# A change to a kernel

A Trainium2 kernel in Tile for eight cores. Each change is traced through the code before it is run; then its result is given, and at the end why.

## The inputs

From the reference program:

~~~python
kernel_name = 'mk_xattn_seq_d2_seqx_r2_630cf9'
~~~

The reference program's inputs, by name, type and shape, before any split over the cores:

~~~text
x: bfloat16 [32, 224, 512]
ctx_512: bfloat16 [32, 750, 256]
L0_xattn_Wq: bfloat16 [512, 512]
L0_xattn_bq: bfloat16 [512]
L0_xattn_Wk: bfloat16 [256, 512]
L0_xattn_bk: bfloat16 [512]
L0_xattn_Wv: bfloat16 [256, 512]
L0_xattn_bv: bfloat16 [512]
L0_xattn_gamma: bfloat16 [512]
L0_xattn_beta: bfloat16 [512]
L1_xattn_Wq: bfloat16 [512, 512]
L1_xattn_bq: bfloat16 [512]
L1_xattn_Wk: bfloat16 [256, 512]
L1_xattn_bk: bfloat16 [512]
L1_xattn_Wv: bfloat16 [256, 512]
L1_xattn_bv: bfloat16 [512]
L1_xattn_gamma: bfloat16 [512]
L1_xattn_beta: bfloat16 [512]
~~~

## The kernel

This version passes the check below.

~~~python
import math
import concourse.bass as bass
from concourse import mybir
from concourse.libnrt import (
    PhysicalAddress,
    get_dma_mask_from_physical,
    logical_to_physical_core_id,
)
from concourse.masks import make_identity
AF = mybir.ActivationFunctionType
ALU = mybir.AluOpType
BF = mybir.dt.bfloat16
F32 = mybir.dt.float32
PSUM = bass.MemoryType.PSUM
NB = 4
T = 224
TH = 112
M = 750
MP = 125
NJ = 6
E = 512
L = 256
SCALE = 1.0 / math.sqrt(E)
EPS = 1e-6
def input_shard_spec():
    b = (("core_a", "core_b", "hbm"), None, None)
    return {"x": b, "ctx_512": b}
def kernel(tc, ins, outs):
    nc = tc.nc
    out = outs[0]
    nc.scalar.preload_act_table_set("natural_log_exp_and_others")
    with (
        tc.tile_pool(name="const", bufs=1) as cp,
        tc.tile_pool(name="work", bufs=2) as wp,
        tc.tile_pool(name="ps", bufs=1, space=PSUM) as pp,
    ):
        wq, wk, wv, bkc, gb, bb = {}, {}, {}, {}, {}, {}
        W = {(l, n): ins[f"L{l}_xattn_{n}"][:] for l in (0, 1) for n in ("Wq", "Wk", "Wv", "bk", "bv", "gamma", "beta")}
        for l in (0, 1):
            wq[l] = cp.tile([128, 4, E], BF, name=f"wq{l}")
            wk[l] = cp.tile([128, 2, E], BF, name=f"wk{l}")
            wv[l] = cp.tile([128, 2, E], BF, name=f"wv{l}")
            bkc[l] = cp.tile([128, 4], BF, name=f"bkc{l}")
            gb[l] = cp.tile([TH, E], BF, name=f"gb{l}")
            bb[l] = cp.tile([TH, E], BF, name=f"bb{l}")
        gcol = cp.tile([128, 4], BF, name="gcol")
        xn = cp.tile([113, 2 * NB, E], BF, name="xn")
        yn = cp.tile([113, 2 * NB, E], BF, name="yn")
        cn = cp.tile([MP, NB, NJ, L], BF, name="cn")
        def load_w(l):
            nc.sync.dma_start(out=wk[l][:], in_=W[l, "Wk"].rearrange("(k p) e -> p k e", p=128))
            wqr = W[l, "Wq"].rearrange("(k p) e -> p k e", p=128)
            for k in range(0, 4, 2):
                nc.sync.dma_start(out=wq[l][:, k:k + 2, :], in_=wqr[:, k:k + 2, :])
            nc.sync.dma_start(out=bkc[l][:], in_=W[l, "bk"].rearrange("(k p) -> p k", p=128))
        def load_b(b):
            nc.sync.dma_start(out=xn[0:TH, 2 * b:2 * b + 2, :], in_=ins["x"][b].rearrange("(h p) e -> p h e", p=TH))
            nc.sync.dma_start(out=cn[:, b], in_=ins["ctx_512"][b].rearrange("(j p) l -> p j l", p=MP))
        with tc.manual_schedule(engines={mybir.EngineType.PE, mybir.EngineType.Activation, mybir.EngineType.DVE, mybir.EngineType.Pool}):
            wz = cp.tile([128, 512], BF, name="wz")
            nc.vector.memset(wz[:], 0.0)
            wps = pp.tile([128, 512], F32, name="tr", bufs=1)
            for _ in range(7):
                nc.tensor.matmul(wps[:], wz[:, 0:128], wz[:], start=True, stop=True)
            load_w(0)
            load_b(0)
            load_b(1)
            nc.sync.dma_start(out=wv[0][:], in_=W[0, "Wv"].rearrange("(k p) e -> p k e", p=128))
            nc.gpsimd.dma_start(out=xn[TH:113, :, :], in_=W[0, "bv"].unsqueeze(0).unsqueeze(0).to_broadcast([1, 2 * NB, E]))
            nc.gpsimd.dma_start(out=yn[TH:113, :, :], in_=W[1, "bv"].unsqueeze(0).unsqueeze(0).to_broadcast([1, 2 * NB, E]))
            nc.gpsimd.dma_start(out=gcol[:], in_=W[0, "gamma"].rearrange("(k p) -> p k", p=128))
            load_b(2)
            load_w(1)
            load_b(3)
            for l in (0, 1):
                if l == 1:
                    nc.sync.dma_start(out=wv[1][:], in_=W[1, "Wv"].rearrange("(k p) e -> p k e", p=128))
                nc.sync.dma_start(out=gb[l][:], in_=W[l, "gamma"].unsqueeze(0).to_broadcast([TH, E]))
                nc.sync.dma_start(out=bb[l][:], in_=W[l, "beta"].unsqueeze(0).to_broadcast([TH, E]))
            idn = cp.tile([128, 128], BF, name="idn")
            make_identity(nc, idn[:])
            ipat = cp.tile([113, 2, TH], BF, name="ipat")
            for h in range(2):
                nc.vector.tensor_copy(ipat[:, h, :], idn[0:113, 0:TH])
            ipat_fix = ipat
            epsc = cp.tile([128, 1], F32, name="epsc")
            nc.vector.memset(epsc[:], EPS)
            rz = [cp.tile([MP, NJ, 113], BF, name=f"rz{i}") for i in range(2)]
            for t in rz:
                nc.vector.memset(t[:], 0.0)
            ctxT = cp.tile([128, NB, 2, NJ, 128], BF, name="ctxT")
            xT = [cp.tile([128, 4, NB * T], BF, name=f"xT{l}") for l in (0, 1)]
            def tpose(dst, src, on_act):
                if on_act:
                    nc.scalar.activation(dst, src, AF.Copy)
                else:
                    nc.vector.tensor_copy(dst, src)
            A = [cp.tile([128, 4, L + 2], BF, name=f"A{l}") for l in (0, 1)]
            wT = {}
            gcolf = cp.tile([128, 4], F32, name="gcolf")
            banks = {"lg": 2, "qk": 1, "sp": 1, "pc": 1, "pr": 2, "tr": 1}
            def w_tk(l):
                wqT = wp.tile([128, 4, 4, 128], BF, name="wqT")
                wkT = wp.tile([128, 4, L + 1], BF, name="wkT")
                wT[l] = (wqT, wkT)
                tk = pp.tile([128, 4, L], BF, name="tr", bufs=1)
                for ft in range(4):
                    for lt in range(2):
                        nc.tensor.transpose(tk[:, ft, lt * 128:lt * 128 + 128], wk[l][:, lt, ft * 128:ft * 128 + 128], idn[:])
                def ev():
                    if l:
                        nc.vector.tensor_copy(wkT[:, :, 0:L], tk[:])
                    else:
                        nc.vector.tensor_copy(wkT[:, 0:2, 0:L], tk[:, 0:2, :])
                        nc.scalar.activation(wkT[:, 2:4, 0:L], tk[:, 2:4, :], AF.Copy)
                    if l:
                        evb()
                        nc.vector.tensor_copy(gcolf[:], gcol[:])
                def evb():
                    nc.vector.tensor_copy(wkT[:, :, L], bkc[l][:])
                return ev if l else (ev, evb)
            def w_tq(l, q, bank, on_act=False):
                wqT = wT[l][0]
                tq = pp.tile([128, 2, 4, 128], BF, name=bank, bufs=banks[bank])
                for i in range(2):
                    for ft in range(4):
                        et = 2 * q + i
                        nc.tensor.transpose(tq[:, i, ft, :], wq[l][:, et, ft * 128:ft * 128 + 128], idn[:])
                def ev():
                    if l:
                        tpose(wqT[:, 2 * q:2 * q + 2], tq[:], on_act)
                    else:
                        nc.vector.tensor_copy(wqT[:, 2 * q], tq[:, 0])
                        nc.scalar.activation(wqT[:, 2 * q + 1], tq[:, 1], AF.Copy)
                return ev
            def w_a(l, et, bank):
                wqT, wkT = wT[l]
                ap = pp.tile([128, 512], F32, name=bank, bufs=banks[bank])
                for ft in range(4):
                    nc.tensor.matmul(ap[:, 0:L + 1], wqT[:, et, ft, :], wkT[:, ft, :], start=(ft == 0), stop=(ft == 3))
                def ev():
                    if l == 0 and et % 2:
                        nc.vector.tensor_copy(A[l][:, et, 0:L + 1], ap[:, 0:L + 1])
                    elif l == 0:
                        nc.scalar.activation(A[l][:, et, 0:L + 1], ap[:, 0:L + 1], AF.Copy)
                    else:
                        nc.scalar.activation(A[l][:, et, 0:L + 1], ap[:, 0:L + 1], AF.Copy, scale=gcolf[:, et:et + 1])
                return ev
            def prep_x(b):
                t = pp.tile([128, 4, 2, TH], BF, name="tr", bufs=1)
                for h in range(2):
                    for et in range(4):
                        nc.tensor.transpose(t[:, et, h, :], xn[0:TH, 2 * b + h, et * 128:et * 128 + 128], idn[0:TH, 0:TH])
                return lambda: nc.vector.tensor_copy(xT[0][:, :, b * T:b * T + T], t[:].rearrange("p e h t -> p e (h t)"))
            def prep_c(b, lt, on_act, bank="tr"):
                t = pp.tile([128, 8, 128], BF, name=bank, bufs=banks[bank])
                for j in range(NJ):
                    nc.tensor.transpose(t[:, j, 0:MP], cn[:, b, j, lt * 128:lt * 128 + 128], idn[0:MP, 0:MP])
                return lambda: tpose(ctxT[:, b, lt, :, 0:MP], t[:, 0:NJ, 0:MP], on_act)
            class Step:
                def __init__(self, l, b):
                    self.l, self.b = l, b
                def q(self):
                    l, b = self.l, self.b
                    qk = pp.tile([128, 2, T], F32, name="qk", bufs=1)
                    for lt in range(2):
                        for et in range(4):
                            nc.tensor.matmul(qk[:, lt, :], A[l][:, et, lt * 128:lt * 128 + 128],
                                             xT[l][:, et, b * T:b * T + T], start=(et == 0), stop=(et == 3))
                    sp = pp.tile([128, 512], F32, name="sp", bufs=1)
                    for et in range(4):
                        nc.tensor.matmul(sp[:, 0:T], A[l][:, et, L:L + 1].to_broadcast([128, 128]), xT[l][:, et, b * T:b * T + T],
                                         start=(et == 0), stop=(et == 3))
                    self.qk_t, self.s_t = qk, sp
                def qev(self):
                    qk, sp = self.qk_t, self.s_t
                    self.qkT = wp.tile([128, 2, T], BF, name="qkT")
                    nc.scalar.activation(self.qkT[:], qk[:], AF.Copy)
                    self.sb = wp.tile([128, T], F32, name="sb")
                    nc.scalar.activation(self.sb[:], sp[:, 0:T], AF.Copy)
                    self.lo = wp.tile([MP, NJ, T], F32, name="lo")
                    self.nm = wp.tile([MP, NJ], F32, name="nm")
                    self.zs = wp.tile([MP, NJ], F32, name="zs")
                    self.P = wp.tile([MP, NJ, T], BF, name="P")
                    self.lg = {}
                def logits(self, jp):
                    lg = self.lg[jp] = pp.tile([MP, 2, 256], F32, name="lg", bufs=2)
                    for i in range(2):
                        j = 2 * jp + i
                        for lt in range(2):
                            nc.tensor.matmul(lg[:, i, 0:T], ctxT[:, self.b, lt, j, 0:MP], self.qkT[:, lt, :],
                                             start=(lt == 0), stop=(lt == 1))
                def ttr(self, j):
                    nc.vector.tensor_tensor_reduce(self.lo[:, j, :], self.lg[j // 2][:, j % 2, 0:T], self.sb[0:MP, :],
                                                   -SCALE, 3.0e38, op0=ALU.add, op1=ALU.min,
                                                   accum_out=self.nm[:, j:j + 1])
                def ex(self, j):
                    nc.scalar.activation(self.P[:, j, :], self.lo[:, j, :], AF.Exp, bias=self.nm[:, j:j + 1], scale=-1.0,
                                         accum_out=self.zs[:, j:j + 1])
                def rc(self, j0, j1):
                    if j0 == 0:
                        self.r = wp.tile([MP, NJ], F32, name="r")
                        self.rz = rz[self.b % 2]
                        self.cs_t = wp.tile([MP, NJ, L], BF, name="cs")
                    nc.vector.reciprocal(self.r[:, j0:j1], self.zs[:, j0:j1])
                def rzc(self):
                    nc.vector.tensor_copy(self.rz[:, :, TH], self.r[:])
                def cs(self, j, eng=nc.vector):
                    eng.tensor_scalar(self.cs_t[:, j, :], cn[:, self.b, j, :], self.r[:, j:j + 1], None, op0=ALU.mult)
                def p1(self, t0=0, t1=T, ident=False):
                    self.p1_t = pp.tile([128, 512], F32, name="sp" if t0 == 0 else "tr", bufs=1)
                    if t0 == 0:
                        self.lm = wp.tile([113, 2, TH], BF, name="lm")
                    for j in range(NJ):
                        nc.tensor.matmul(self.p1_t[0:113, t0:t1], self.rz[:, j, :], self.P[:, j, t0:t1],
                                         start=(j == 0), stop=(j == NJ - 1 and not ident))
                    if ident:
                        nc.tensor.matmul(self.p1_t[0:113, t0:t1], idn[0:TH, 0:113], idn[0:TH, 0:TH],
                                         start=False, stop=True)
                def lmev(self, t0=0, t1=T, on_act=False):
                    o, i = self.lm[:].rearrange("p h t -> p (h t)"), ipat[:].rearrange("p h t -> p (h t)")
                    if on_act:
                        nc.scalar.activation(o[:, t0:t1], self.p1_t[0:113, t0:t1], AF.Copy)
                    else:
                        nc.vector.tensor_tensor(o[:, t0:t1], self.p1_t[0:113, t0:t1], i[:, t0:t1], op=ALU.add)
                def pc(self, lt, js, t0=0, t1=T):
                    if not hasattr(self, "pc_t"):
                        self.pc_t = pp.tile([128, 2, T], F32, name="pc" if t0 == 0 else "qk", bufs=1)
                    if not hasattr(self, "pcT"):
                        self.pcT = wp.tile([128, 2, T], BF, name="pcT")
                    for j in js:
                        nc.tensor.matmul(self.pc_t[:, lt, t0:t1], self.cs_t[:, j, lt * 128:lt * 128 + 128],
                                         self.P[:, j, t0:t1], start=(j == 2 and (lt == 0 or t1 - t0 < T)),
                                         stop=(j == 5 and (lt == 1 or t1 - t0 < T)))
                def pcev(self, t0=0, t1=T):
                    nc.scalar.activation(self.pcT[:, :, t0:t1], self.pc_t[:, :, t0:t1], AF.Copy)
                def pr(self, h):
                    l, b = self.l, self.b
                    res = xn if l == 0 else yn
                    if h == 0:
                        self.st = wp.tile([TH, 2, 6], F32, name="st")
                        self.mv = wp.tile([TH, 2, 2], F32, name="mv")
                        self.rs_t = wp.tile([TH, 2], F32, name="rs")
                        self.nmr = wp.tile([TH, 2], F32, name="nmr")
                        self.n = wp.tile([TH, 2, E], BF, name="n")
                        self.prs = {}
                    pr = self.prs[h] = pp.tile([TH, E], F32, name="pr", bufs=2)
                    nc.tensor.matmul(pr[:], self.lm[:, h, :], res[:, 2 * b + h, :], start=True, stop=False)
                    for lt in range(2):
                        nc.tensor.matmul(pr[:], self.pcT[:, lt, h * TH:h * TH + TH], wv[l][:, lt, :],
                                         start=False, stop=(lt == 1))
                def bn(self, h):
                    nc.vector.bn_stats(self.st[:, h, :], self.prs[h][:])
                    nc.vector.bn_aggr(self.mv[:, h, :], self.st[:, h, :])
                def rs(self, h0=0, h1=2):
                    rs, mv = self.rs_t[:, h0:h1], self.mv[:, h0:h1]
                    nc.scalar.activation(rs, mv[:, :, 1], AF.Ln, bias=epsc[0:TH, :])
                    nc.scalar.activation(rs, rs, AF.Exp, scale=-0.5)
                def nmrc(self, h0=0, h1=2):
                    nc.vector.scalar_tensor_tensor(self.nmr[:, h0:h1], self.mv[:, h0:h1, 0], -1.0,
                                                   self.rs_t[:, h0:h1], op0=ALU.mult, op1=ALU.mult)
                def final1(self, h):
                    self.t = wp.tile([TH, E], BF, name="g")
                    for e in (slice(0, E // 2), slice(E // 2, E)):
                        nc.vector.scalar_tensor_tensor(self.t[:, e], self.prs[h][:, e], self.mv[:, h, 0:1],
                                                       gb[1][:, e], op0=ALU.subtract, op1=ALU.mult)
                def final2(self, h, e0, e1):
                    nc.vector.scalar_tensor_tensor(fin[self.b, h][:, e0:e1], self.t[:, e0:e1], self.rs_t[:, h:h + 1],
                                                   bb[1][:, e0:e1], op0=ALU.mult, op1=ALU.add)
                def norm(self, h):
                    nc.scalar.activation(self.n[:, h, :], self.prs[h][:], AF.Identity, bias=self.nmr[:, h:h + 1],
                                         scale=self.rs_t[:, h:h + 1])
                def ntr(self):
                    t = pp.tile([128, 4, 2, TH], BF, name="tr", bufs=1)
                    for h in range(2):
                        for et in range(4):
                            nc.tensor.transpose(t[:, et, h, :], self.n[:, h, et * 128:et * 128 + 128], idn[0:TH, 0:TH])
                    return lambda: nc.vector.tensor_copy(xT[1][:, :, self.b * T:self.b * T + T],
                                                         t[:].rearrange("p e h t -> p e (h t)"))
                def affine(self, h, eng):
                    g = wp.tile([TH, E], BF, name="g")
                    eng.tensor_tensor(g[:], self.n[:, h, :], gb[self.l][:], op=ALU.mult)
                    dst = yn[0:TH, 2 * self.b + h, :] if self.l == 0 else fin[self.b, h][:]
                    eng.tensor_tensor(dst, g[:], bb[self.l][:], op=ALU.add)
            pieces = {b: [(0, 0, E), (1, 0, E)] for b in range(NB)}
            pieces[NB - 1] = [(0, 0, E), (1, 0, E // 2), (1, E // 2, E)]
            recv = {(b, p): cp.tile([TH, 8, p[2] - p[1]], BF, name=f"recv{b}_{p[0]}_{p[1]}")
                    for b in range(NB) for p in pieces[b]}
            keys = list(recv)
            fin = {(b, h): cp.tile([TH, E], BF, name=f"fin{b}_{h}") for b in range(NB) for h in range(2)}
            def send(cc, b, pc):
                key = (b, pc)
                h, e0, e1 = pc
                src_t = fin[b, h][:, e0:e1]
                rv, sem = recv[key], cc.sems[keys.index(key)]
                for arm in tc.SwitchCoreId([mybir.EngineType.Pool, mybir.EngineType.SP], n=128):
                    me = arm.logical % 8
                    base = arm.logical - me
                    root = logical_to_physical_core_id(base, arm.node_id_4)
                    if me:
                        pa = PhysicalAddress.from_phys(root, node_id=arm.node_id_4)
                        cc.remote_dma(rv[:, me], src_t, remote_sem=sem, pid=pa.pnc,
                                      routing_id=pa.rid,
                                      dma_engine_mask=get_dma_mask_from_physical(arm.pa.phys, root))
                    else:
                        if key == keys[0]:
                            cc.wait_entry_barrier(synchronizes=[t[:] for t in recv.values()])
                        n_inc = 0
                        for k in range(1, 8):
                            src = logical_to_physical_core_id(base + k, arm.node_id_4)
                            n_inc += bin(get_dma_mask_from_physical(src, root)).count("1")
                        ov = out[:].rearrange("(r b) (h p) e -> p r b h e", b=NB, p=TH)
                        nc.sync.dma_start(out=ov[:, 0, b, h, e0:e1], in_=src_t)
                        cc.wait_inc(sem, n_inc, acquire=[rv[:]])
                        nc.sync.dma_start(out=ov[:, 1:8, b, h, e0:e1], in_=rv[:, 1:8])
            S = [Step(0, b) for b in range(NB)] + [Step(1, b) for b in range(NB)]
            ev_k = w_tk(0)
            ev_k[0]()
            ev0 = w_tq(0, 0, "pr")
            ev0()
            ev1 = w_tq(0, 1, "pr")
            ev1()
            ev_k[1]()
            ev = [w_a(0, 0, "qk"), w_a(0, 1, "pc")]
            ex0 = prep_x(0)
            for e in ev:
                e()
            ev = [w_a(0, 2, "lg"), w_a(0, 3, "lg")]
            ex0()
            for e in ev:
                e()
            ev = [prep_c(0, 0, False, "pr"), prep_c(0, 1, True, "pr")]
            S[0].q()
            for e in ev:
                e()
            S[0].qev()
            fill = {
                0: "x1 c10 c11 x2 c20 c21",
                1: "x3 tk tq0 tq1",
                2: "c30 c31 n0 a0,a1",
                3: "a2,a3 - n1",
                4: "- - n2",
                5: "- - n3",
            }
            def filler(w, k):
                bank = "pr" if k == 0 else "tr"
                if w[0] == "x":
                    return prep_x(int(w[1]))
                if w[0] == "c":
                    return prep_c(int(w[1]), int(w[2]), w == "c20", bank)
                if w[0] == "n":
                    return S[int(w[1])].ntr()
                if w == "tk":
                    return w_tk(1)
                if w[:2] == "tq":
                    return w_tq(1, int(w[2]), "tr")
                return w_a(1, int(w[1]), ("tr", "qk")[int(w[1]) % 2])
            with tc.collective(replica_groups=[list(range(8))], shared_outs=[t[:] for t in recv.values()],
                               sems=len(keys)) as cc:
                pend = []
                late = lambda: None
                for k in range(8):
                    nx = S[k]
                    pv = S[k - 1] if k >= 1 else None
                    qq = S[k + 1] if k + 1 < 8 else None
                    fl = fill.get(k, "").split()
                    def fpe():
                        w = fl.pop(0) if fl else "-"
                        if w != "-":
                            for u in w.split(","):
                                pend.append(filler(u, k))
                    def fev():
                        while pend:
                            pend.pop(0)()
                    if pv:
                        pv.lmev()
                    nx.logits(0)
                    nx.logits(1)
                    if not pv:
                        fpe()
                    for j in range(4):
                        if j == 2:
                            fev()
                        nx.ttr(j)
                        nx.ex(j)
                    nx.rc(0, 2)
                    nx.cs(0, nc.gpsimd)
                    nx.cs(1, nc.gpsimd)
                    late()
                    late = lambda: None
                    if pv:
                        pv.pr(0)
                    fpe()
                    nx.logits(2)
                    fev()
                    if k == 7:
                        pv.bn(0)
                        pv.rs(0, 1)
                    nx.ttr(4)
                    nx.ttr(5)
                    nx.ex(4)
                    nx.ex(5)
                    if k == 7:
                        pv.pr(1)
                        nx.rc(2, 4)
                        nx.cs(2)
                        nx.cs(3)
                        pv.final1(0)
                        nx.rc(4, 6)
                        nx.cs(4)
                        nx.cs(5)
                        nx.rzc()
                        pv.final2(0, 0, E)
                        send(cc, pv.b, pieces[pv.b][0])
                        warm = pp.tile([128, 512], F32, name="tr", bufs=1)
                        for _ in range(6):
                            nc.tensor.matmul(warm[:], wz[:, 0:128], wz[:], start=True, stop=True)
                        h0, h1 = (0, TH), (TH, T)
                        js = (2, 3, 0, 1, 4, 5)
                        pv.bn(1)
                        for lt in range(2):
                            nx.pc(lt, js, *h0)
                        nx.pcev(*h0)
                        nx.p1(*h0, ident=True)
                        nx.lmev(*h0, on_act=True)
                        pv.rs(1, 2)
                        pv.final1(1)
                        pv.final2(1, 0, E)
                        send(cc, pv.b, pieces[pv.b][1])
                        del nx.pc_t
                        nx.pc(0, js, *h1)
                        nx.pr(0)
                        nx.bn(0)
                        nx.pc(1, js, *h1)
                        nx.pcev(*h1)
                        nx.p1(*h1, ident=True)
                        nx.lmev(*h1, on_act=True)
                        nx.rs(0, 1)
                        nx.final1(0)
                        nx.final2(0, 0, E // 2)
                        nx.final2(0, E // 2, E)
                        send(cc, NB - 1, pieces[NB - 1][0])
                        nx.pr(1)
                        nx.bn(1)
                        nx.rs(1, 2)
                        nx.final1(1)
                        for p in pieces[NB - 1][1:]:
                            nx.final2(*p)
                            send(cc, NB - 1, p)
                        break
                    nx.rc(2, 4)
                    nx.cs(2)
                    nx.cs(3)
                    if pv:
                        pv.pr(1)
                    fpe()
                    fev()
                    if pv:
                        pv.bn(0)
                        pv.bn(1)
                    if qq:
                        qq.q()
                        qq.qev()
                    fpe()
                    split = pv and pv.l == 1
                    if split:
                        pv.rs(0, 1)
                        pv.nmrc(0, 1)
                    elif pv:
                        pv.rs()
                    nx.rc(4, 6)
                    nx.cs(4)
                    nx.cs(5)
                    nx.rzc()
                    if split:
                        pv.norm(0)
                        pv.rs(1, 2)
                    elif pv:
                        pv.nmrc()
                        pv.norm(0)
                    fev()
                    if split:
                        pv.affine(0, nc.vector)
                        pv.nmrc(1, 2)
                    for js in ((2, 3, 0, 1), (4, 5)):
                        for lt in range(2):
                            nx.pc(lt, js)
                    nx.pcev()
                    if pv:
                        pv.norm(1)
                    nx.p1()
                    fpe()
                    if not pv:
                        fev()
                        fpe()
                        fev()
                    assert not fl
                    if pv and pv.l == 1:
                        send(cc, pv.b, pieces[pv.b][0])
                        pv.affine(1, nc.gpsimd)
                        send(cc, pv.b, pieces[pv.b][1])
                    elif pv:
                        pv.affine(0, nc.gpsimd)
                        def late(pv=pv):
                            pv.affine(1, nc.gpsimd)
~~~

## The check

Each version is built for the chip and then run in the instruction-level simulator with its race detector on. The run must end, and the outputs must be finite and agree with the reference within bounds. A version can fail by a data race, a semaphore race, a deadlock, NaN or inf, wrong values, a read of memory that it has not written, or a refusal by the build. The simulator fills memory that was never written with NaN and refuses most reads of bytes that still belong to an earlier tile. Tile gives a tile its slot at its first write; tiles of one tag take their slots in the order in which the code first writes them, while other ready work may be reordered; a deadlock over slots is found when the kernel is built.

## Change 1, to the kernel above

~~~diff
--- before.py
+++ after.py
@@ -19,12 +19,13 @@
 MP = 125
 NJ = 6
 E = 512
+LS = 32
 L = 256
 SCALE = 1.0 / math.sqrt(E)
 EPS = 1e-6
 def input_shard_spec():
     b = (("core_a", "core_b", "hbm"), None, None)
-    return {"x": b, "ctx_512": b}
+    return {"x": b, "ctx_512": b, "L1_xattn_Wk": (("core_a", "core_b", "hbm"), None)}
 def kernel(tc, ins, outs):
     nc = tc.nc
     out = outs[0]
@@ -38,7 +39,7 @@
         W = {(l, n): ins[f"L{l}_xattn_{n}"][:] for l in (0, 1) for n in ("Wq", "Wk", "Wv", "bk", "bv", "gamma", "beta")}
         for l in (0, 1):
             wq[l] = cp.tile([128, 4, E], BF, name=f"wq{l}")
-            wk[l] = cp.tile([128, 2, E], BF, name=f"wk{l}")
+            wk[l] = cp.tile([128, 2, E] if l == 0 else [LS, E], BF, name=f"wk{l}")
             wv[l] = cp.tile([128, 2, E], BF, name=f"wv{l}")
             bkc[l] = cp.tile([128, 4], BF, name=f"bkc{l}")
             gb[l] = cp.tile([TH, E], BF, name=f"gb{l}")
@@ -48,7 +49,7 @@
         yn = cp.tile([113, 2 * NB, E], BF, name="yn")
         cn = cp.tile([MP, NB, NJ, L], BF, name="cn")
         def load_w(l):
-            nc.sync.dma_start(out=wk[l][:], in_=W[l, "Wk"].rearrange("(k p) e -> p k e", p=128))
+            nc.sync.dma_start(out=wk[l][:], in_=W[l, "Wk"].rearrange("(k p) e -> p k e", p=128) if l == 0 else W[l, "Wk"])
             wqr = W[l, "Wq"].rearrange("(k p) e -> p k e", p=128)
             for k in range(0, 4, 2):
                 nc.sync.dma_start(out=wq[l][:, k:k + 2, :], in_=wqr[:, k:k + 2, :])
@@ -95,29 +96,33 @@
                     nc.scalar.activation(dst, src, AF.Copy)
                 else:
                     nc.vector.tensor_copy(dst, src)
-            A = [cp.tile([128, 4, L + 2], BF, name=f"A{l}") for l in (0, 1)]
+            A0 = cp.tile([128, 4, L + 2], BF, name="A0")
+            a1own = cp.tile([128, 4, LS], BF, name="a1own")
+            a1s = cp.tile([128, 4, 2], BF, name="a1s")
+            a1all = cp.tile([128, 4, L], BF, name="a1all")
             wT = {}
-            gcolf = cp.tile([128, 4], F32, name="gcolf")
             banks = {"lg": 2, "qk": 1, "sp": 1, "pc": 1, "pr": 2, "tr": 1}
             def w_tk(l):
+                lw = (L, LS)[l]
                 wqT = wp.tile([128, 4, 4, 128], BF, name="wqT")
-                wkT = wp.tile([128, 4, L + 1], BF, name="wkT")
+                wkT = cp.tile([128, 4, lw + 1], BF, name=f"wkT{l}")
                 wT[l] = (wqT, wkT)
-                tk = pp.tile([128, 4, L], BF, name="tr", bufs=1)
+                tk = pp.tile([128, 4, lw], BF, name="tr", bufs=1)
                 for ft in range(4):
-                    for lt in range(2):
-                        nc.tensor.transpose(tk[:, ft, lt * 128:lt * 128 + 128], wk[l][:, lt, ft * 128:ft * 128 + 128], idn[:])
+                    for lt in range(2 - l):
+                        w = min(lw, 128)
+                        nc.tensor.transpose(tk[:, ft, lt * w:lt * w + w],
+                                            wk[l][:, lt, ft * 128:ft * 128 + 128] if l == 0 else wk[l][:, ft * 128:ft * 128 + 128],
+                                            idn[0:w, 0:w])
                 def ev():
                     if l:
-                        nc.vector.tensor_copy(wkT[:, :, 0:L], tk[:])
+                        nc.vector.tensor_copy(wkT[:, :, 0:lw], tk[:])
+                        evb()
                     else:
                         nc.vector.tensor_copy(wkT[:, 0:2, 0:L], tk[:, 0:2, :])
                         nc.scalar.activation(wkT[:, 2:4, 0:L], tk[:, 2:4, :], AF.Copy)
-                    if l:
-                        evb()
-                        nc.vector.tensor_copy(gcolf[:], gcol[:])
                 def evb():
-                    nc.vector.tensor_copy(wkT[:, :, L], bkc[l][:])
+                    nc.vector.tensor_copy(wkT[:, :, lw], bkc[l][:])
                 return ev if l else (ev, evb)
             def w_tq(l, q, bank, on_act=False):
                 wqT = wT[l][0]
@@ -133,19 +138,38 @@
                         nc.vector.tensor_copy(wqT[:, 2 * q], tq[:, 0])
                         nc.scalar.activation(wqT[:, 2 * q + 1], tq[:, 1], AF.Copy)
                 return ev
-            def w_a(l, et, bank):
-                wqT, wkT = wT[l]
+            def w_a(et, bank):
+                wqT, wkT = wT[0]
                 ap = pp.tile([128, 512], F32, name=bank, bufs=banks[bank])
                 for ft in range(4):
                     nc.tensor.matmul(ap[:, 0:L + 1], wqT[:, et, ft, :], wkT[:, ft, :], start=(ft == 0), stop=(ft == 3))
                 def ev():
-                    if l == 0 and et % 2:
-                        nc.vector.tensor_copy(A[l][:, et, 0:L + 1], ap[:, 0:L + 1])
-                    elif l == 0:
-                        nc.scalar.activation(A[l][:, et, 0:L + 1], ap[:, 0:L + 1], AF.Copy)
+                    if et % 2:
+                        nc.vector.tensor_copy(A0[:, et, 0:L + 1], ap[:, 0:L + 1])
                     else:
-                        nc.scalar.activation(A[l][:, et, 0:L + 1], ap[:, 0:L + 1], AF.Copy, scale=gcolf[:, et:et + 1])
+                        nc.scalar.activation(A0[:, et, 0:L + 1], ap[:, 0:L + 1], AF.Copy)
                 return ev
+            def w_a1(cc):
+                wqT, wkT = wT[1]
+                ap = pp.tile([128, 4, 64], F32, name="tr", bufs=1)
+                for et in range(4):
+                    for ft in range(4):
+                        nc.tensor.matmul(ap[:, et, 0:LS + 1], wqT[:, et, ft, :], wkT[:, ft, :],
+                                         start=(ft == 0), stop=(ft == 3))
+                def ev():
+                    g = gcol[:].unsqueeze(2)
+                    nc.vector.tensor_tensor(a1own[:], ap[:, :, 0:LS], g.to_broadcast([128, 4, LS]), op=ALU.mult)
+                    nc.vector.tensor_tensor(a1s[:, :, 0:1], ap[:, :, LS:LS + 1], g, op=ALU.mult)
+                    n = cc.remote_dma_broadcast_einops(a1all[:].rearrange("p t (r l) -> p t r l", r=8), a1own[:],
+                                                       remote_sem=cc.sems[len(keys)], repeat="R p t l -> S p t R l")
+                    cc.wait_inc(cc.sems[len(keys)], n, acquire=[a1all[:]])
+                return ev
+            def a_lhs(l, et, lt):
+                if l == 0:
+                    return A0[:, et, lt * 128:lt * 128 + 128]
+                return a1all[:, et, lt * 128:lt * 128 + 128]
+            def a_col(l, et):
+                return (A0[:, et, L:L + 1] if l == 0 else a1s[:, et, 0:1]).to_broadcast([128, 128])
             def prep_x(b):
                 t = pp.tile([128, 4, 2, TH], BF, name="tr", bufs=1)
                 for h in range(2):
@@ -165,11 +189,11 @@
                     qk = pp.tile([128, 2, T], F32, name="qk", bufs=1)
                     for lt in range(2):
                         for et in range(4):
-                            nc.tensor.matmul(qk[:, lt, :], A[l][:, et, lt * 128:lt * 128 + 128],
+                            nc.tensor.matmul(qk[:, lt, :], a_lhs(l, et, lt),
                                              xT[l][:, et, b * T:b * T + T], start=(et == 0), stop=(et == 3))
                     sp = pp.tile([128, 512], F32, name="sp", bufs=1)
                     for et in range(4):
-                        nc.tensor.matmul(sp[:, 0:T], A[l][:, et, L:L + 1].to_broadcast([128, 128]), xT[l][:, et, b * T:b * T + T],
+                        nc.tensor.matmul(sp[:, 0:T], a_col(l, et), xT[l][:, et, b * T:b * T + T],
                                          start=(et == 0), stop=(et == 3))
                     self.qk_t, self.s_t = qk, sp
                 def qev(self):
@@ -321,11 +345,11 @@
             ev1 = w_tq(0, 1, "pr")
             ev1()
             ev_k[1]()
-            ev = [w_a(0, 0, "qk"), w_a(0, 1, "pc")]
+            ev = [w_a(0, "qk"), w_a(1, "pc")]
             ex0 = prep_x(0)
             for e in ev:
                 e()
-            ev = [w_a(0, 2, "lg"), w_a(0, 3, "lg")]
+            ev = [w_a(2, "lg"), w_a(3, "lg")]
             ex0()
             for e in ev:
                 e()
@@ -336,9 +360,9 @@
             S[0].qev()
             fill = {
                 0: "x1 c10 c11 x2 c20 c21",
-                1: "x3 tk tq0 tq1",
-                2: "c30 c31 n0 a0,a1",
-                3: "a2,a3 - n1",
+                1: "tk tq0 tq1 x3",
+                2: "a c30 c31 n0",
+                3: "- - n1",
                 4: "- - n2",
                 5: "- - n3",
             }
@@ -354,9 +378,9 @@
                     return w_tk(1)
                 if w[:2] == "tq":
                     return w_tq(1, int(w[2]), "tr")
-                return w_a(1, int(w[1]), ("tr", "qk")[int(w[1]) % 2])
-            with tc.collective(replica_groups=[list(range(8))], shared_outs=[t[:] for t in recv.values()],
-                               sems=len(keys)) as cc:
+                return w_a1(cc)
+            with tc.collective(replica_groups=[list(range(8))], shared_outs=[t[:] for t in recv.values()] + [a1all[:]],
+                               sems=len(keys) + 1) as cc:
                 pend = []
                 late = lambda: None
                 for k in range(8):
~~~

### Trace

1. Hunks in order.
   - Constants and spec: `LS = 32`; `L1_xattn_Wk` is now sharded over eight cores on dim 0.
   - `wk[1]` becomes `[32, 512]`, and `load_w(1)` copies the shard directly.
   - `A` is replaced by `A0`, `a1own`, `a1s`, `a1all`; `gcolf` goes; `wkT` moves to the `const` pool with per-layer names.
   - `w_tk` takes width 256 or 32, with PSUM tag `tr`.
   - `w_a` serves layer 0 only. The new `w_a1` uses one `tr` tile, two DVE multiplies, a broadcast and a wait on `cc.sems[len(keys)]`.
   - `q` reads through `a_lhs` and `a_col`. Layer 0 call sites are renamed.
   - `fill` rows 1, 2 and 3 change, and `filler` ends in `w_a1(cc)`.
   - The collective gains `a1all` in `shared_outs` and one semaphore.

2. Shard shape. Wk has L = 256 rows, and 256/8 = 32 = `LS`, so `W[1,"Wk"]` is `[32, 512]`, equal to `wk[1]`. Layer 0 keeps `(k p) e -> p k e` with k = 2. Both shapes agree. `W` takes `ins[...][:]` whole, so no other line expects 256 rows for layer 1.

3. Transposes for l = 1. `range(2 - l)` gives lt = 0 only and w = 32. The input is `wk[1][:, ft*128:ft*128+128]`, i.e. [32,128]; the identity is `idn[0:32,0:32]`; the output is `tk[:, ft, 0:32]`, i.e. [128,32]. The output is bf16 in PSUM; the Trainium skill says such a transpose writes 2-byte slots in pairs as 4-byte words, correct when runs are even and 4-byte aligned. Here each run has 32 elements and starts at ft*64 bytes, so both conditions hold. For l = 0, w = 128 reproduces the old indices.

4. `wkT1` is `[128, 4, 33]`. `ev` writes columns 0:32 and then `evb` writes column 32 from `bkc[1]`. All 33 columns are written before `w_a1` reads `wkT[:, ft, :]`. For layer 0, `evb` still writes column 256 through `ev_k[1]()`.

5. `w_a1` in PSUM. `ap` is [128,4,64] fp32, 1024 bytes, one bank. For et = 0, four matmuls go to columns 0:33; et = 1 starts at column 64, and so on to et = 3 at 192:225. Could the start of et = 1 damage et = 0? A start clears the accumulate bits of the bank and not its data, and group et = 0 is finished by then. No two groups are open together, so the sums survive.

6. DVE operands. `a1own` takes `ap` (PSUM) times `gcol` broadcast (SBUF), with bf16 output in SBUF. One PSUM input is allowed, and both inputs start at partition 0. `gcol` is [128,4], so `unsqueeze(2)` broadcasts to [128,4,32] and indexes row e = et*128 + p, the same as the old `gcolf[:, et:et + 1]`. Both `gcol` and its DMA remain. `a1s[:, :, 0:1]` gets column 32 times gamma, as the old column L did. Only column 0 of `a1s` is read. Unread columns 33:64 of `ap` stay unread.

7. Broadcast layout. The destination `a1all` viewed as `p t r l` has r = 8, l = 32. `repeat="R p t l -> S p t R l"` puts sender R at block R of every receiver S. Column r*32 + l of `a1all` is therefore Wk row r*32 + l, provided the rank order is the shard order. The output code places core `logical % 8` at `r`, over `x` sharded by the same axes, so the order is consistent. `a_lhs(1, et, lt)` then reads lt*128..+128, i.e. four sender blocks. Columns match `ctxT`, whose l order is unchanged.

8. Fill order, k = 1, with four `fpe` calls: tk after `pr(0)`, evacuated at the next `fev`; tq0 evacuated after `fpe`; tq1 evacuated by the `fev` after `norm(0)`; x3 queued after `p1` and left in `pend`. At k = 2 the `fev` at j == 2 evacuates x3 into `xT[0]`. `S[3].q()` comes later at k = 2, so x3 is in place.

9. k = 2: `a` runs at the first `fpe`, after both tq tiles and `wkT1` are evacuated at k = 1. Its tile takes `tr` after x3 has been evacuated. c30 is evacuated before `S[3].q`, and c31 by the `fev` before `pc`. `S[3].logits` at k = 3 finds both halves. n0 is fourth and pends to k = 3; its inputs `S[0].n` were written at k = 1.

10. k = 3: the `fev` at j == 2 evacuates n0 into `xT[1]`, before `S[4].q()` in the same pass. n1 is third, with `tr` free. `S[2].n` reuses the slot of `S[0].n`; its first write is `norm(0)` at k = 3, after the n0 transposes in program order. The read-then-write dependency holds it. `assert not fl` sees four words at k = 1 and 2 and three at k = 3, so it stays quiet. Rows 4 and 5 are unchanged.

11. Reads of `a1all`. First reader: `S[4].q` at k = 3. The acquire `cc.wait_inc(cc.sems[len(keys)], n, acquire=[a1all[:]])` is at k = 2, with the count returned by the broadcast itself. The semaphore index len(keys) = 9 exists, since `sems=len(keys) + 1` and `pieces` gives 2+2+2+3 = 9 keys. It is used once, so no second increment stream can fill its count.

12. Deadlock question. Each core issues its broadcast before its wait, and the broadcast reads only `a1own`, which depends on local loads and PE/DVE work. The Pool work of k = 2 ahead of it is `cs(0)`, `cs(1)` and the late affine of S[0], none of which needs `a1all`. SP loads do not need it either. No cycle appears, whichever queue carries the wait.

13. Peer readiness. Could a remote write land in a peer's `a1all` before that peer owns it? `a1all` is a `const` tile with no earlier local writer and one write round, so no local write-after-read exists. The explicit `wait_entry_barrier` is only in the root arm, with `synchronizes` listing `recv` alone. Sending arms in `send` issue `remote_dma` with no explicit barrier line, so either the send carries the wait or the collective does. Whether the broadcast call carries it too, and how the root's later barrier call behaves after it, is inside the builder and not printed. This remains the one open risk; a race would be its likely form.

14. Space. Savings: two `wkT` slots (4112 B), A1 (2064 B), half of `wk1` (1024 B) and `gcolf`. Additions: `wkT0` 2056 B, `wkT1` 264 B, `a1all` 2048 B, `a1own` 256 B, and small `a1s`. SBUF use falls, and PSUM tags are the same.

15. Weighing. Shapes, scaling, column order, slot turnover and the moved fill items all close. The riskiest new access is the remote write of `a1all`; its read side closes with `cc.wait_inc(..., acquire=[a1all[:]])`. The entry side rests on the broadcast call inside a collective that lists `a1all` in `shared_outs`. A pass is the likelier outcome, with a data race or a build refusal around the entry barrier as the main alternative.

Verdict before the run: it passes the check (chance of passing: 66 in 100).

### Result

The version passed the check.

## Why change 1 passed

A near version read memory that it had not written, or went out of bounds:

~~~text
concourse.bass_interp.WorkerFailure: Worker process crashed during simulation: 1 (exit code 1), 2 (exit code 1), 3 (exit code 1), 4 (exit code 1), 5 (exit code 1), 6 (exit code 1), 7 (exit code 1), 8 (exit code 1)
Worker 1 raised RuntimeError: Attempt to read data for sbuf tensor ctxT_171 (id: 28) accessed memory that's uninitialized
(The other workers' errors are in this exception's `raised`, and on stderr.)
~~~

From that version to this one:

~~~diff
--- before.py
+++ after.py
@@ -362,5 +362,5 @@
                 0: "x1 c10 c11 x2 c20 c21",
                 1: "tk tq0 tq1 x3",
-                2: "a c30 n0 c31",
+                2: "a c30 c31 n0",
                 3: "- - n1",
                 4: "- - n2",
~~~

The easiest break is the placement of c31 in `2: "a c30 c31 n0"`. At k = 2 the four `fpe()` calls take the words in order. The third comes after `qq.qev()`, and the `fev()` after `pv.norm(0)` writes its result; the fourth comes after `nx.p1()`, and its evacuation stays in `pend`.

At k = 3 the loop writes `nx.logits(0)` and `nx.logits(1)` before the `fev()` at `j == 2`. Those matmuls read `ctxT[:, self.b, lt, j, 0:MP]` for both `lt` values of b = 3. With c31 third, `tpose(ctxT[:, b, lt, :, 0:MP], ...)` precedes them in program order, so Tile sees a write and then a read.

The near version's row, `"a c30 n0 c31"`, put c31 fourth, so `ctxT[:, 3, 1]` was read before its write. Its message names `ctxT_171` as uninitialized. Only `logits` reads `ctxT`, and `S[3].logits(0)` is the first call that reads the part the late copy writes. n0 can be fourth because its `xT[1]` columns are first read by `S[4].q()`, later in k = 3 than that `fev()`.

The deciding rule comes from the code and the message: an evacuation deferred in `pend` must be written before its reader. For the new exchange, a settled fact makes later reads of `a1all` wait through `acquire=[a1all[:]]`.

The trace in hindsight. Step 9 decided the point the near run tests: "c31 by the `fev` before `pc`", ahead of `S[3].logits` at k = 3. Recounted: 9 keys; 4112 + 2064 + 1024 + 16 = 7216 B saved against 2056 + 264 + 2048 + 256 + 16 = 4640 B added.

Step 12 left open "whichever queue carries the wait"; by the settled facts `wait_inc` executes nothing by default and holds no engine. Step 13 rested on unprinted builder behaviour at entry and ranked that above the c31 order. The pass shows that the detector reported no race there; it does not print what orders the entry, and it settles nothing about the chip.

To carry over. When filler work is reordered in a loop that defers evacuations, find which `fev()` writes each result and compare it with the first reader in the next trip; only work first read after that trip's `fev()` can take the last slot.
